# A change to a kernel

A Trainium2 kernel in raw Bass. Each change is traced through the code before it is run; then its result is given, and at the end why.

## The inputs

From the reference program:

~~~python
kernel_name = 'mk_xattn_ffn_d2_seqx_r4_b799e8'
~~~

The reference program's inputs, by name, type and shape:

~~~text
x: float32 [8, 256, 256]
ctx_1024: float32 [8, 256, 256]
mask_BxSxS2_bk1: bool [8, 256, 256]
L0_xattn_Wq: float32 [256, 256]
L0_xattn_bq: float32 [256]
L0_xattn_Wk: float32 [256, 256]
L0_xattn_bk: float32 [256]
L0_xattn_Wv: float32 [256, 256]
L0_xattn_bv: float32 [256]
L0_xattn_Wo: float32 [256, 256]
L0_xattn_bo: float32 [256]
L0_ffn_w_gate: float32 [704, 256]
L0_ffn_w_up: float32 [704, 256]
L0_ffn_w_down: float32 [256, 704]
L1_xattn_W_Q: float32 [256, 1024]
L1_xattn_W_K: float32 [256, 1024]
L1_xattn_W_V: float32 [256, 1024]
L1_xattn_W_O: float32 [1024, 256]
L1_ffn_w1: float32 [256, 1024]
L1_ffn_b1: float32 [1024]
L1_ffn_w2: float32 [1024, 256]
L1_ffn_b2: float32 [256]
~~~

## The kernel

This version passes the check below. Parts that the changes do not touch are left out, as marked.

~~~python
from contextlib import ExitStack
import concourse.bass as bass
from concourse import mybir
F32 = mybir.dt.float32
U8 = mybir.dt.uint8
I32 = mybir.dt.int32
ALU = mybir.AluOpType
ACT = mybir.ActivationFunctionType
AX_X = mybir.AxisListType.X
P = 128
BATCH, SEQ, DM = 8, 256, 256
GROUP = 512
TILES = GROUP // P
GROUPS = BATCH * SEQ // GROUP
KC = DM // P
HEADS = 16
DK0, DK1 = 16, 64
PAD0 = 32
QUADS = HEADS * PAD0 // P
PAIRS = HEADS * DK1 // P
UNITS = HEADS * (GROUP // SEQ)
FF0, FF1 = 704, 1024
FC0 = -(-FF0 // P)
FC1 = FF1 // P
BLOCK = 16
LN_EPS = 1e-5
CLIP = 1e-12
MASKED = -1.0e30
FIX = 1.5 * 2.0 ** 15
STEP = 0.25
KNOT = 1.5 * 2.0 ** 21
DOWN = STEP / 2 - 2.0 ** -9
EXPONENT = 0x7F800000
GRID = 1.5 * 2.0 ** 22
TIES_DOWN = 1.0 + 2.0 ** -21
PRING, TRING = 5, 3
LEAD = 3
GELUS = 5
AHEAD, BEHIND = 2, 2
FINISH_AT = range(8, 8 + 4 * TILES, 4)
VALUES_AT = (1, TILES)
HALF_FF = FF0 // 2
PIECE = 384
PIECES_FIRST, PIECE_EVERY = 5, 3
class Jobs:
    def __init__(self):
        self.turns = [0] * 8
        self.place = {}
    def add(self, key, bank):
        self.place[key] = (bank, self.turns[bank])
        self.turns[bank] += 1
class Pass:
    def __init__(self, jobs, ahead, again, turn):
        self.jobs, self.ahead, self.again, self.turn = jobs, ahead, again, turn
    def count(self, key, done):
        bank, n = self.jobs.place[key]
        return self.turn * self.again[bank] + (self.ahead[bank] + n + done)
def jobs_layer0(with_last_layer):
    jobs = Jobs()
    for m in range(QUADS):
        jobs.add(("k0", m), 4 + m)
    for t in range(TILES):
        jobs.add(("v0", t), t)
    for c in range(KC):
        jobs.add(("xT0", c), 6 + c)
    if with_last_layer:
        jobs_last_hidden(jobs)
    for m in range(QUADS):
        jobs.add(("q0", m), m)
    if with_last_layer:
        jobs_last_out(jobs)
    for i in range(UNITS):
        jobs.add(("s0", i), i % 4)
        jobs.add(("t0", i), 4 + i % 2)
    for q in range(QUADS):
        jobs.add(("pv0", q), 6 + q % 2)
    for q in range(QUADS):
        jobs.add(("sum0", q), q)
    for t in range(TILES):
        jobs.add(("o0", t), 4 + t)
    return jobs
def jobs_last_hidden(jobs):
    for c in range(KC):
        jobs.add(("xT3", c), 4 + c)
    for m in range(FC1):
        jobs.add(("f", m), m % 4)
def jobs_last_out(jobs):
    for t in range(TILES):
        jobs.add(("o2", t), 4 + t)
def jobs_weights(weight_jobs):
    jobs = Jobs()
    for n in range(len(weight_jobs)):
        jobs.add(("w", n), n % 8)
    return jobs
def jobs_middle():
    jobs = Jobs()
    for m in range(PAIRS):
        jobs.add(("k1", m), m)
    for c in range(KC):
        jobs.add(("xT1", c), 4 + c)
    for t in range(TILES + 2):
        if t < TILES:
            for n in range(4):
                jobs.add(("gu", t, n), n)
        if t in VALUES_AT:
            for n in range(2):
                jobs.add(("v1", VALUES_AT.index(t), n), (6, 0)[VALUES_AT.index(t)] + n)
        if 1 <= t <= TILES:
            for n in range(2):
                jobs.add(("hT", t - 1, n), 4 + n)
        if t >= 2:
            jobs.add(("d", t - 2), 6 + t % 2)
    for t in range(len(VALUES_AT), TILES):
        for n in range(2):
            jobs.add(("v1", t, n), (2 * t - 2 + n) % 4)
    for c in range(KC):
        jobs.add(("xT2", c), 4 + c)
    for m in range(PAIRS):
        jobs.add(("q1", m), (m + 2) % 8)
    for i in range(UNITS):
        jobs.add(("s1", i), i % 4)
        jobs.add(("t1", i), 4 + i % 2)
    for p in range(PAIRS):
        jobs.add(("pv1", p), 6 + p % 2)
    for t in range(TILES):
        jobs.add(("o1", t), t)
    return jobs
def jobs_last_layer():
    jobs = Jobs()
    jobs_last_hidden(jobs)
    jobs_last_out(jobs)
    return jobs
def unit0(i):
    return i // 8, i // 4 % 2, i % 4
def unit1(i):
    return i // 4, i // 2 % 2, i % 2
def xattn_ffn_twice(nc, x, ctxT, mask, wq0, bq0, wk0, bk0, wv0, bv0, wo0, wgate, wup, wdown,
                    wq1, wk1, wv1, wo1, w1, b1, w2, b2, ident, spread, out):
    up_blocks = [(w, r, c) for w in range(2) for r in range(FC0) for c in range(KC)]
    down_blocks = [(2, r, c) for r in range(KC) for c in range(FC0)]
    weight_blocks = up_blocks + down_blocks
    weight_jobs = [weight_blocks[n:n + 4] for n in range(0, len(weight_blocks), 4)]
    opening, weights, middle, crossing, closing = (
        jobs_layer0(False), jobs_weights(weight_jobs), jobs_middle(), jobs_layer0(True), jobs_last_layer())
    nothing = [0] * 8
    before_loop = [a + b for a, b in zip(opening.turns, weights.turns)]
    before_last = [a + b for a, b in zip(before_loop, middle.turns)]
    in_turn = [a + b for a, b in zip(middle.turns, crossing.turns)]
    def opening_pass():
        return Pass(opening, nothing, nothing, 0)
    def weights_pass():
        return Pass(weights, opening.turns, nothing, 0)
    def middle_pass(g):
        return Pass(middle, before_loop, in_turn, g)
    def crossing_pass(g):
        return Pass(crossing, before_last, in_turn, g)
    def closing_pass():
        return Pass(closing, before_last, in_turn, GROUPS - 1)
    with ExitStack() as ctx:
        def sb(name, shape, dt=F32):
            return ctx.enter_context(nc.sbuf_tensor(name, shape, dt))
        def sem(name):
            return ctx.enter_context(nc.semaphore(name))
        bank = [ctx.enter_context(nc.psum_tensor(f"bank{b}", [P, 512], F32)) for b in range(8)]
        wq0_s, wk0_s = sb("wq0_s", [P, KC, QUADS * P]), sb("wk0_s", [P, KC, QUADS * P])
        wv0_s, wo0_s = sb("wv0_s", [P, KC, DM]), sb("wo0_s", [P, QUADS, DM])
        wgu_s = sb("wgu_s", [P, KC, 2, FF0])
        wd_s = sb("wd_s", [P, FC0, DM])
        wq1_s, wk1_s, wv1_s = (sb(n, [P, KC, HEADS * DK1]) for n in ("wq1_s", "wk1_s", "wv1_s"))
        wo1_s = sb("wo1_s", [P, PAIRS, DM])
        w1_s, w2_s = sb("w1_s", [P, KC, FF1]), sb("w2_s", [P, FC1, DM])
        bq0_s, bk0_s, b1_s = sb("bq0_s", [P, QUADS]), sb("bk0_s", [P, QUADS]), sb("b1_s", [P, FC1])
        bv0_s, b2_s = sb("bv0_s", [P, DM]), sb("b2_s", [P, DM])
        ident_s, spread_s = sb("ident_s", [P, P]), sb("spread_s", [P, P])
        holder = sb("holder", [P, 1 + UNITS])
        minus_half = sb("minus_half", [P, TILES])
        gelu_bias = sb("gelu_bias", [P, 3])
        x_s, ctxT_s = sb("x_s", [P, TILES, DM]), sb("ctxT_s", [P, KC, GROUP])
        mask_s, maskbias = sb("mask_s", [P, 4, SEQ // 4], I32), sb("maskbias", [P, 4, SEQ])
        res_a, res_b = sb("res_a", [P, TILES, DM]), sb("res_b", [P, TILES, DM])
        xn, xnT = sb("xn", [P, TILES, DM]), sb("xnT", [P, KC, GROUP])
        ffn_out = sb("ffn_out", [P, TILES, DM])
        stats, moments = sb("stats", [P, TILES, 6]), sb("moments", [P, TILES, 2])
        var_eps, rstd = sb("var_eps", [P, TILES]), sb("rstd", [P, TILES])
        v0 = sb("v0", [P, TILES, HEADS, PAD0])
        big_q, big_k, big_v, big_c = (sb(n, [P, 8, GROUP]) for n in ("big_q", "big_k", "big_v", "big_c"))
        ring = sb("ring", [P, PRING + TRING, 2 * SEQ])
        row_max, row_sum, row_inv = (sb(n, [P, UNITS, 2]) for n in ("row_max", "row_sum", "row_inv"))
        block_max, scale, inv_scale = (sb(n, [P, TILES * DM // BLOCK]) for n in ("block_max", "scale", "inv_scale"))
        xn0 = res_a
        k0, q0 = big_k[:, 0:QUADS, :], big_k[:, QUADS:2 * QUADS, :]
        c0raw, c0 = big_c[:, 0:QUADS, :], big_c[:, QUADS:2 * QUADS, :]
        q1, k1, c1 = big_q, big_k, big_c
        v1 = big_v[:, :, :].rearrange("p (t n) c -> p t (n c)", t=TILES)
        hT = big_c[:, 0:FC0, :]
        yT = big_q
        gelu_buf = [big[:, 4 * n:4 * n + 4, :] for big, n in ((big_v, 0), (big_v, 1), (big_c, 0), (big_c, 1), (ring, 0))]
        xn0T = ring[:, 4:4 + KC, :]
        probs = [ring[:, n, :].rearrange("p (a k) -> p a k", a=2) for n in range(PRING)]
        probsT = [ring[:, PRING + n, :].rearrange("p (a q) -> p a q", a=2) for n in range(TRING)]
        flat_ring = ring[:, :, :].rearrange("p n c -> p (n c)")
        fp4_temps = flat_ring[:, 0:1024], flat_ring[:, 1024:2048]
        hid = [flat_ring[:, 2048 + n * FC0 * P:2048 + (n + 1) * FC0 * P] for n in range(2)]
        gate_raw = big_q[:, :, :].rearrange("p a b -> p (a b)")[:, 0:FC0 * DM].rearrange("p (r k) -> p r k", k=DM)
        up_raw = big_q[:, :, :].rearrange("p a b -> p (a b)")[:, FC0 * DM:2 * FC0 * DM].rearrange("p (r k) -> p r k", k=DM)
        down_raw = big_v[:, 0:3, :].rearrange("p a b -> p (a b)").rearrange("p (r k) -> p r k", r=KC)
        weight_pieces = [raw.rearrange("p r k -> p (r k)")[:, n:n + PIECE] for raw in (gate_raw, up_raw) for n in range(0, FC0 * DM, PIECE)]
        weight_pieces += [down_raw[:, r, n * HALF_FF:(n + 1) * HALF_FF] for r in range(KC) for n in range(2)]
        def piece(n):
            cols = weight_pieces[n].shape[-1]
            blocks, of = cols // BLOCK, n % 2 * (PIECE // BLOCK)
            return (weight_pieces[n].rearrange("p (b e) -> p b e", e=BLOCK), scale[:, of:of + blocks], inv_scale[:, of:of + blocks],
                    big_v[:, 3 + n % 2, 0:cols], big_v[:, 5 + n % 2, 0:cols])
        keys_loaded, values_loaded, queries_loaded = sem("keys_loaded"), sem("values_loaded"), sem("queries_loaded")
        rest_loaded, fp4_loaded, l1_loaded = sem("rest_loaded"), sem("fp4_loaded"), sem("l1_loaded")
        x_loaded, ctx_loaded, mask_loaded = sem("x_loaded"), sem("ctx_loaded"), sem("mask_loaded")
        stored, out_free = sem("stored"), sem("out_free")
        consts_set, fp4_cleared = sem("consts_set"), sem("fp4_cleared")
        bq0_scaled, wscale, wnormal, wstep, wquant = sem("bq0_scaled"), sem("wscale"), sem("wnormal"), sem("wstep"), sem("wquant")
        filled = [sem(f"filled{b}") for b in range(8)]
        drained = [sem(f"drained{b}") for b in range(8)]
        ln_stats, ln_moments, ln_var, ln_rstd, xn_ready = (sem(n) for n in ("ln_stats", "ln_moments", "ln_var", "ln_rstd", "xn_ready"))
        quant = sem("quant")
        max0, inv0, clipped0 = sem("max0"), sem("inv0"), sem("clipped0")
        bias_ready, exp1, inv1, norm1_dve, norm1_pool = (sem(n) for n in ("bias_ready", "exp1", "inv1", "norm1_dve", "norm1_pool"))
        silu_ready, hid_ready = sem("silu_ready"), sem("hid_ready")
        g_knot, g_line, g_low, g_high, g_relu, g_diff, y_ready = (sem(n) for n in ("g_knot", "g_line", "g_low", "g_high", "g_relu", "g_diff", "y_ready"))
        o_bias, o_round, out_ready = sem("o_bias"), sem("o_round"), sem("out_ready")
        def is_filled(at, key):
            return filled[at.jobs.place[key][0]], at.count(key, 1)
        def is_drained(at, key):
            return drained[at.jobs.place[key][0]], at.count(key, 1)
        def psum(at, key):
            return bank[at.jobs.place[key][0]]
        def fill(at, key):
            return filled[at.jobs.place[key][0]]
        def drain(at, key):
            return drained[at.jobs.place[key][0]]
        x_d = x.rearrange("(g t p) d -> g p t d", p=P, t=TILES)
        out_d = out.rearrange("(g t p) d -> g t p d", p=P, t=TILES)
        ctxT_d = ctxT.rearrange("(c p) (g n) -> g p c n", p=P, n=GROUP)
        mask_d = mask.rearrange("(g b) (a p) k -> g p (b a) k", b=2, p=P)
        block = ctx.enter_context(nc.Block())
        @block.sync
        def _(sp):
            def load_group(g):
                sp.dma_start(x_s[:], x_d[bass.ds(g, 1)].rearrange("a p t d -> p (a t) d")).then_inc(x_loaded, 16)
            def load_ctx(g):
                src = ctxT_d[bass.ds(g, 1)].rearrange("a p c n -> p (a c) n")
                sp.dma_start(ctxT_s[:], src).then_inc(ctx_loaded, 16)
            def load_mask(g):
                src = mask_d[bass.ds(g, 1)].rearrange("a p m k -> p (a m) k")
                sp.dma_start(mask_s[:], src).then_inc(mask_loaded, 16)
            def store_group(g):
                for t in range(TILES):
                    sp.wait_ge(out_ready, g * TILES + t + 1)
                    dst = out_d[bass.ds(g, 1), t].rearrange("a p d -> p (a d)")
                    sp.dma_start(dst, res_b[:, t, :]).then_inc(stored, 16)
                sp.wait_ge(stored, g * (16 * TILES) + 16 * TILES)
                sp.sem_inc(out_free, 1)
# ... lines 261 to 290 left out
            def ln_power(n):
                pool.wait_ge(ln_var, n + 1)
                pool.tensor_tensor(rstd[:], var_eps[:], minus_half[:], ALU.pow).then_inc(ln_rstd, 1)
            def mask_to_bias():
                pool.tensor_scalar(maskbias[:], mask_s[:].bitcast(U8), MASKED, None, ALU.mult).then_inc(bias_ready, 1)
            def normalize_second_heads(g):
                for i in range(UNITS):
                    if unit1(i)[2] == 1:
                        pool.wait_ge(inv1, g * UNITS + i + 1)
                        for a in range(2):
                            ins = pool.tensor_tensor(probs[i % PRING][:, a, :], probs[i % PRING][:, a, :],
                                                     row_inv[:, i, a:a + 1].to_broadcast([P, SEQ]), ALU.mult)
                        ins.then_inc(norm1_pool, 1)
            def gelu_difference(g, m, buf):
                pool.wait_ge(g_high, g * FC1 + m + 1)
                pool.tensor_tensor(buf[:, 2, :], buf[:, 3, :], buf[:, 2, :], ALU.subtract).then_inc(g_diff, 1)
            def gelu_finish(g, m, buf):
                pool.wait_ge(g_relu, g * FC1 + m + 1)
                pool.wait_ge(g_line, g * (3 * FC1) + 3 * m + 3)
                pool.tensor_tensor(yT[:, m, :], buf[:, 1, :], buf[:, 0, :], ALU.add).then_inc(y_ready, 1)
            def gelu(g):
                for m in range(FC1 + 1):
                    if m < FC1:
                        gelu_difference(g, m, gelu_buf[m % GELUS])
                    if m >= 1:
                        gelu_finish(g, m - 1, gelu_buf[(m - 1) % GELUS])
            def normalize_piece(n):
                src, sc, inv, val, pw = piece(n)
                pool.wait_ge(wscale, 4 * n + 4)
                pool.tensor_tensor(val.rearrange("p (b e) -> p b e", e=BLOCK), src, inv.unsqueeze(2).to_broadcast(list(src.shape)),
                                   ALU.mult).then_inc(wnormal, 1)
            def round_piece(n):
                src, sc, inv, val, pw = piece(n)
                pool.wait_ge(wstep, 2 * n + 2)
                pool.tensor_tensor(val, val, pw, ALU.add).then_inc(wquant, 1)
                pool.wait_ge(wquant, 3 * n + 1)
                pool.tensor_tensor(val, val, pw, ALU.subtract).then_inc(wquant, 1)
                pool.wait_ge(wquant, 3 * n + 2)
                pool.tensor_tensor(src, val.rearrange("p (b e) -> p b e", e=BLOCK), sc.unsqueeze(2).to_broadcast(list(src.shape)),
                                   ALU.mult).then_inc(wquant, 1)
# ... lines 331 to 355 left out
            def columns_first(w):
                return w.rearrange("(c p) n -> p c n", p=P)
# ... lines 358 to 381 left out
            def evacuate_xT(at, s, dst):
                for c in range(KC):
                    key = (f"xT{s}", c)
                    act.wait_ge(*is_filled(at, key))
                    act.activation(dst[:, c, :], psum(at, key)[:], ACT.Copy).then_inc(drain(at, key), 1)
            def evacuate_probsT(at, s, u):
                key = (f"t{s}", u)
                act.wait_ge(*is_filled(at, key))
                act.activation(probsT[u % TRING][:, :, :].rearrange("p a q -> p (a q)"), psum(at, key)[:], ACT.Copy).then_inc(drain(at, key), 1)
            def hidden(at, m, buf):
                act.wait_ge(*is_filled(at, ("f", m)))
                act.activation(buf[:, 0, :], psum(at, ("f", m))[:], ACT.Identity, bias=b1_s[:, m:m + 1]).then_inc(drain(at, ("f", m)), 1)
            def gelu_ends(g, m, buf):
                act.wait_ge(g_knot, g * (4 * FC1) + 4 * m + 4)
                act.activation(buf[:, 3, :], buf[:, 2, :], ACT.Gelu, bias=gelu_bias[:, 0:1]).then_inc(g_low, 1)
                act.wait_ge(g_low, g * FC1 + m + 1)
                act.activation(buf[:, 2, :], buf[:, 2, :], ACT.Gelu, bias=gelu_bias[:, 1:2]).then_inc(g_high, 1)
            def gelu_above(g, m, buf):
                act.activation(buf[:, 0, :], buf[:, 0, :], ACT.Relu, bias=gelu_bias[:, 2:3]).then_inc(g_relu, 1)
            def layer0_query(at, m):
                act.wait_ge(*is_filled(at, ("q0", m)))
                act.activation(q0[:, m, :], psum(at, ("q0", m))[:], ACT.Identity, bias=bq0_s[:, m:m + 1],
                               scale=float(DK0) ** -0.5).then_inc(drain(at, ("q0", m)), 1)
# ... lines 405 to 417 left out
            def layer0_inputs(at):
                for m in range(QUADS):
                    act.wait_ge(*is_filled(at, ("k0", m)))
                    act.activation(k0[:, m, :], psum(at, ("k0", m))[:], ACT.Identity, bias=bk0_s[:, m:m + 1]).then_inc(drain(at, ("k0", m)), 1)
                evacuate_xT(at, 0, xn0T)
# ... lines 423 to 437 left out
            def evacuate_values(at, t, n):
                key = ("v1", t, n)
                act.wait_ge(*is_filled(at, key))
                act.activation(v1[:, t, 512 * n:512 * (n + 1)], psum(at, key)[:], ACT.Copy).then_inc(drain(at, key), 1)
# ... lines 442 to 501 left out
        def _(dve):
            def blocks_of(ap, nb):
                return ap.rearrange("p (b e) -> p b e", b=nb)
# ... lines 505 to 543 left out
            def step_piece(n):
                src, sc, inv, val, pw = piece(n)
                dve.wait_ge(wnormal, n + 1)
                dve.tensor_scalar(pw.bitcast(I32), val.bitcast(I32), EXPONENT, None, ALU.bitwise_and).then_inc(wstep, 1)
                dve.wait_ge(wstep, 2 * n + 1)
                dve.tensor_scalar(pw, pw, 1.0, GRID, ALU.max, ALU.mult).then_inc(wstep, 1)
# ... lines 550 to 562 left out
            def add_residual(at, name, before, after):
                for t in range(TILES):
                    dve.wait_ge(*is_filled(at, (name, t)))
                    dve.tensor_tensor(after[:, t, :], psum(at, (name, t))[:, 0:DM], before[:, t, :], ALU.add).then_inc(drain(at, (name, t)), 1)
                for t in range(TILES):
                    dve.wait_ge(*is_drained(at, (name, t)))
# ... lines 569 to 596 left out
            def finish_tile(at, g, t):
                dve.wait_ge(*is_drained(at, ("o2", t)))
                dve.tensor_scalar(ffn_out[:, t, :], ffn_out[:, t, :], FIX, FIX, ALU.add, ALU.subtract).then_inc(o_round, 1)
                dve.wait_ge(o_round, g * TILES + t + 1)
                dve.tensor_tensor(res_b[:, t, :], ffn_out[:, t, :], res_b[:, t, :], ALU.add).then_inc(out_ready, 1)
            def layer0_values(at):
                for t in range(TILES):
                    dve.wait_ge(*is_filled(at, ("v0", t)))
                    dve.tensor_tensor(v0[:, t, :, 0:DK0], psum(at, ("v0", t))[:, 0:DM].rearrange("p (h d) -> p h d", d=DK0),
                                      bv0_s[:].rearrange("p (h d) -> p h d", d=DK0), ALU.add).then_inc(drain(at, ("v0", t)), 1)
            def layer0_heads(at, units, finished_group):
                g = finished_group
                for i in range(UNITS + 1):
# ... lines 610 to 622 left out
                    if g is None:
                        n = PIECES_FIRST + i // PIECE_EVERY
                        if i % PIECE_EVERY == 1 and n < len(weight_pieces):
                            scale_piece(n)
                        if i % PIECE_EVERY == 1 + PIECE_EVERY // 2 and n <= len(weight_pieces):
                            step_piece(n - 1)
                    elif i in FINISH_AT:
# ... lines 630 to 702 left out
            step_piece(0)
            for n in range(2, PIECES_FIRST):
                scale_piece(n)
                step_piece(n - 1)
# ... lines 707 to 723 left out
            def wait_free(at, key):
                value = at.count(key, 0)
                if not (isinstance(value, int) and value == 0):
                    pe.wait_ge(drained[at.jobs.place[key][0]], value)
            def product(at, key, dst, pairs):
                wait_free(at, key)
                for n, (lhsT, rhs) in enumerate(pairs):
                    ins = pe.matmul(dst, lhsT, rhs, start=(n == 0), stop=(n == len(pairs) - 1))
                ins.then_inc(fill(at, key), 1)
            def transpose_xn(at, s, src):
                for c in range(KC):
                    key = (f"xT{s}", c)
                    wait_free(at, key)
                    for t in range(TILES):
                        ins = pe.transpose(psum(at, key)[:, t * P:(t + 1) * P], src[:, t, c * P:(c + 1) * P], ident_s[:])
                    ins.then_inc(fill(at, key), 1)
            def transpose_probs(at, key, u):
                wait_free(at, key)
                for a in range(2):
                    for c in range(2):
                        ins = pe.transpose(psum(at, key)[:, c * SEQ + a * P:c * SEQ + (a + 1) * P],
                                           probs[u % PRING][:, a, c * P:(c + 1) * P], ident_s[:])
                ins.then_inc(fill(at, key), 1)
            def transpose_weights(at):
                pe.wait_ge(wquant, 3 * len(weight_pieces))
                for n, blocks in enumerate(weight_jobs):
                    key = ("w", n)
                    wait_free(at, key)
                    for j, (w, r, c) in enumerate(blocks):
                        raw = (gate_raw, up_raw, down_raw)[w]
                        ins = pe.transpose(psum(at, key)[:, j * P:(j + 1) * P], raw[:, r, c * P:(c + 1) * P], ident_s[:])
                    ins.then_inc(fill(at, key), 1)
            def last_hidden(at):
                transpose_xn(at, 3, xn)
                for c in range(KC):
                    pe.wait_ge(*is_drained(at, ("xT3", c)))
                for m in range(FC1):
                    product(at, ("f", m), psum(at, ("f", m))[:], [(w1_s[:, c, m * P:(m + 1) * P], xnT[:, c, :]) for c in range(KC)])
            def last_out(at, g):
                for t in range(TILES):
                    wait_free(at, ("o2", t))
                for m in range(FC1):
                    pe.wait_ge(y_ready, g * FC1 + m + 1)
                    for t in range(TILES):
                        key = ("o2", t)
                        ins = pe.matmul(psum(at, key)[:, 0:DM], yT[:, m, t * P:(t + 1) * P], w2_s[:, m, :], start=(m == 0), stop=(m == FC1 - 1))
                        if m == FC1 - 1:
                            ins.then_inc(fill(at, key), 1)
            def layer0_context(at):
                for m in range(QUADS):
                    product(at, ("k0", m), psum(at, ("k0", m))[:], [(wk0_s[:, c, m * P:(m + 1) * P], ctxT_s[:, c, :]) for c in range(KC)])
                for t in range(TILES):
                    product(at, ("v0", t), psum(at, ("v0", t))[:, 0:DM],
                            [(ctxT_s[:, c, t * P:(t + 1) * P], wv0_s[:, c, :]) for c in range(KC)])
            def layer0_queries(at):
                for c in range(KC):
                    pe.wait_ge(*is_drained(at, ("xT0", c)))
                for m in range(QUADS):
                    product(at, ("q0", m), psum(at, ("q0", m))[:], [(wq0_s[:, c, m * P:(m + 1) * P], xn0T[:, c, :]) for c in range(KC)])
# ... lines 783 to 819 left out
            def values(at, t):
                for n in range(2):
                    product(at, ("v1", t, n), psum(at, ("v1", t, n))[:],
                            [(ctxT_s[:, c, t * P:(t + 1) * P], wv1_s[:, c, 512 * n:512 * (n + 1)]) for c in range(KC)])
# ... lines 824 to 926 left out
def kernel(**inputs):
# ... lines 928 to 931 left out
    def head_columns(w):
        padded = np.zeros((w.shape[0], HEADS, PAD0), w.dtype)
        padded[:, :, 0:DK0] = w.reshape(w.shape[0], HEADS, DK0)
        return padded.reshape(w.shape[0], HEADS * PAD0)
    def as_columns(b):
        return b.reshape(-1, P).T
# ... lines 938 to 967 left out
    for name, a in arrays.items():
        arrays[name] = np.ascontiguousarray(a)
        args[name] = nc.dram_tensor(name, a.shape, mybir.dt.from_np(a.dtype), kind="ExternalInput").ap()
    args["out"] = nc.dram_tensor("out", (BATCH * SEQ, DM), F32, kind="ExternalOutput").ap()
# ... lines 972 to 975 left out
~~~

## The check

Each version is built for the chip and then run in the instruction-level simulator with its race detector on. The run must end, and the outputs must be finite and agree with the reference within bounds. A version can fail by a data race, a semaphore race, a deadlock, NaN or inf, wrong values, a read of memory that it has not written, or a refusal by the build. The simulator fills memory that was never written with NaN and refuses most reads of bytes that still belong to an earlier tile.

## Change 1, to the kernel above

~~~diff
--- before.py
+++ after.py
@@ -41,7 +41,7 @@
 VALUES_AT = (1, TILES)
 HALF_FF = FF0 // 2
 PIECE = 384
-PIECES_FIRST, PIECE_EVERY = 5, 3
+PIECES_FIRST, PIECE_EVERY = 3, 2
 class Jobs:
     def __init__(self):
         self.turns = [0] * 8
~~~

### Trace

1. The diff has one hunk. `PIECES_FIRST, PIECE_EVERY` goes from 5, 3 to 3, 2. Both are read in the Vector queue: in the prologue `for n in range(2, PIECES_FIRST)`, and in `layer0_heads` under `if g is None`. They place the `scale_piece` and `step_piece` calls. Semaphores touched are `wscale`, `wnormal`, `wstep`, `wquant`; buffers are `block_max`, `scale`, `inv_scale`, the temporaries in `big_v[3..6]`, and the raw weights in `big_q` and `big_v[0..2]`. No shape changes.

2. How many pieces are there? `FC0 = -(-704 // 128)` is 6, so `FC0 * DM` is 1536. In steps of `PIECE` = 384 that gives 4 pieces for `gate_raw` and 4 for `up_raw`. `down_raw` adds KC × 2 = 4. So `len(weight_pieces)` is 12, pieces 0 to 11, none altered by the diff.

3. Old schedule, as a baseline. The prologue prints `step_piece(0)`, then n = 2, 3, 4 gives `scale_piece(n)` and `step_piece(n - 1)`, so steps 0 to 3 are done. In the loop, i runs 0 to 32 (UNITS = 16 × 2 = 32). Scale fires at i % 3 == 1: i = 1 gives n = 5, and i = 19 gives n = 11. Step fires at i % 3 == 1 + 3 // 2 = 2: i = 2 gives step 4, i = 20 step 10, and i = 23 (n = 12) step 11. All twelve steps are issued.

4. New prologue. `range(2, 3)` gives n = 2 only: `scale_piece(2)`, `step_piece(1)`. Steps 0 and 1 are done, leaving `wstep` at 4. The calls that scale pieces 0 and 1 lie in left-out lines, which do not depend on this count as far as is printed.

5. New scale calls in the loop. The condition is i % 2 == 1 with n = 3 + i // 2: i = 1 gives 3, i = 3 gives 4, i = 17 gives 11, and i = 19 gives 12, which `n < len(weight_pieces)` rejects. Pieces 3 to 11 are each scheduled once, so scaling has no gap in program order.

6. New step calls in the loop. The line is `if i % PIECE_EVERY == 1 + PIECE_EVERY // 2 and n <= len(weight_pieces)`. With `PIECE_EVERY` = 2 the right side is 1 + 1 = 2, while i % 2 is 0 or 1. At i = 0, 1, 2, at i = 16 and at i = 32 the test is false; it is false for every i. `step_piece(2)` to `step_piece(11)` are never issued here. Does another printed place issue them? The `elif i in FINISH_AT` branch is not taken for `g is None`, and the only other printed calls are in the prologue.

7. Who needs those steps? In `round_piece(n)`, `pool.wait_ge(wstep, 2 * n + 2)` asks for 6 at n = 2. Printed increments of `wstep` come only from `step_piece`, two per call, total 4. `round_piece(2)` therefore blocks the Pool queue, which the Trainium skill describes as strict FIFO, so later Pool work does not pass it. `wquant` stops at 6, from pieces 0 and 1. `transpose_weights` holds `pe.wait_ge(wquant, 3 * len(weight_pieces))`, which is 36 and is never met.

8. Could a race come first? `scale_piece(4)` reuses the parity-0 halves of `scale` and `inv_scale`, which piece 2 uses in `normalize_piece(2)` and in the third operation of `round_piece(2)`. Formerly the wait `dve.wait_ge(wnormal, n + 1)` inside the earlier step also stood between. The waits in `scale_piece` are left out, so whether Vector stops at piece 4 or runs on is not settled. Rewriting `scale` safely needs piece 2's last read to be over, which suggests a `wquant` wait there; then Vector stops too, at i = 3. An unordered write to `inv_scale` is possible only if no such wait exists.

9. Weighing: the missing ten steps are certain on every schedule, and Pool and TensorE wait on counts that cannot be reached. The `inv_scale` race depends on unseen lines. Operands and sizes are unchanged, so nothing points to a build refusal. The forecast is a hang, met first at `round_piece(2)`'s wait for `wstep` 6.

Verdict before the run: it deadlocks (chance of passing: 2 in 100).

### Result

The version deadlocked.

~~~text
DeadlockException: Deadlock detected!
simulate(): machine quiescent with 42 timeline(s) still parked — deadlock:
  core 0 I-181: parked on SemWait { wait: SyncWait { sync_type: semaphore, id: 116, ant_name: Some("wstep"), wait_mode: sem_ge_imm, wait_value: Some(6), wait_reg: None }, receive_overhead_ns: 35 }
  core 0 I-2018: parked on SemWait { wait: SyncWait { sync_type: semaphore, id: 117, ant_name: Some("wquant"), wait_mode: sem_ge_imm, wait_value: Some(9), wait_reg: None }, receive_overhead_ns: 7 }
[cut]
~~~

## Trying a fix

Steps 6 and 7 found it: `wstep` awaited at 6 by I-181 is the wait of `round_piece(2)`; I-2018, awaiting `wquant` 9, is likely step 8's Vector wait. The cut message shows no more. The repair needs a reachable remainder that keeps `scale_piece(n)` before `step_piece(n - 1)`.

~~~diff
--- before.py
+++ after.py
@@ -625,5 +625,5 @@
                         if i % PIECE_EVERY == 1 and n < len(weight_pieces):
                             scale_piece(n)
-                        if i % PIECE_EVERY == 1 + PIECE_EVERY // 2 and n <= len(weight_pieces):
+                        if i % PIECE_EVERY == PIECE_EVERY - 1 and n <= len(weight_pieces):
                             step_piece(n - 1)
                     elif i in FINISH_AT:
~~~

With a period of 2 the test holds at odd i: i = 1 issues `scale_piece(3)` and then `step_piece(2)`, and i = 19 issues `step_piece(11)`, so `wstep` reaches 24 and `wquant` can reach 36. The order of piece calls is that of the passing kernel; a period of 3 still gives remainder 2. The remaining risk is the new interleaving with the attention work in left-out lines, which is small because the piece calls keep their own waits. Chance of passing: 94 in 100.

The patched version passed the check.

The run confirms that a residue the period can reach ends the hang; it was in the simulator, not on a chip. The patch cures the fault and keeps both new numbers, adding no wait. It gives up only the extra trip that the old formula meant to put between `scale_piece(n)` and `step_piece(n - 1)`; both now fall in one trip at a period of 2. That "the piece calls keep their own waits" rests, for `scale_piece`, on left-out lines. At a period of 1, `i % PIECE_EVERY == 1` would need mending too.

## Why change 1 failed

The rule that decides the case is in the code: a wait needs as many increments as it names, and a residue test issues none unless its residue is below the period. Before the change the period of 3 protected these lines, since `1 + PIECE_EVERY // 2` gave 2, which `i % 3` reaches. A chip would hang too, though that was not run: the debugging page of the Trainium skill lists unsatisfiable semaphore waits as a cause of hangs.

The trace in hindsight. Step 6 decided it by testing the residue, and step 7 turned it into counts. Step 8 rested on the left-out `scale_piece` and left open whether Vector runs on into a race on `inv_scale`; the second wait in the message likely closes that, since its count is the one that releases piece 2's buffers to piece 4. Step 4 relied on left-out lines for scaling pieces 0 and 1, and step 6 on there being no unprinted call of `step_piece`; the pass of the patched version agrees with both.

To carry over. When a change alters the period of work spread over a loop by residue tests, check that each residue is smaller than the new period, and count the issued increments up to the last trip against the highest wait.
